# A change to a kernel

A Trainium2 kernel in Tile. Each change is traced through the code before it is run; then its result is given, and at the end why.

## The inputs

From the reference program:

~~~python
kernel_name = 'mk_flamingo_gated_d2_seqx_r4_b9f3e1'
~~~

The reference program's inputs, by name, type and shape:

~~~text
x: float32 [32, 112, 256]
ctx_512: float32 [32, 375, 128]
g_xattn: float32 [2]
g_ffn: float32 [2]
L0_xattn_Wq: float32 [256, 256]
L0_xattn_bq: float32 [256]
L0_xattn_Wk: float32 [128, 256]
L0_xattn_bk: float32 [256]
L0_xattn_Wv: float32 [128, 256]
L0_xattn_bv: float32 [256]
L0_xattn_Wo: float32 [256, 256]
L0_xattn_bo: float32 [256]
L0_ffn_wf: float32 [256, 256]
L0_ffn_uf: float32 [256, 256]
L0_ffn_bf: float32 [256]
L0_ffn_wi: float32 [256, 256]
L0_ffn_ui: float32 [256, 256]
L0_ffn_bi: float32 [256]
L0_ffn_wc: float32 [256, 256]
L0_ffn_uc: float32 [256, 256]
L0_ffn_bc: float32 [256]
L0_ffn_wo: float32 [256, 256]
L0_ffn_uo: float32 [256, 256]
L0_ffn_bo: float32 [256]
L0_ffn_in_c: float32 [256]
L1_xattn_Wq: float32 [256, 1024]
L1_xattn_Wk: float32 [128, 1024]
L1_xattn_Wv: float32 [128, 1024]
L1_xattn_Wo: float32 [1024, 256]
L1_xattn_bo: float32 [256]
L1_ffn_centroids: float32 [64, 256]
L1_ffn_expert_biases: float32 [64]
L1_ffn_Ws_up: float32 [256, 128]
L1_ffn_Ws_down: float32 [128, 256]
L1_ffn_W_up: float32 [64, 256, 128]
L1_ffn_W_down: float32 [64, 128, 256]
~~~

## The kernel

This version passes the check below.

~~~python
from contextlib import ExitStack
import concourse.bass as bass
import concourse.tile as tile
from concourse import mybir
from concourse._compat import with_exitstack
from concourse.masks import make_identity
F32 = mybir.dt.float32
BF16 = mybir.dt.bfloat16
I32 = mybir.dt.int32
AF = mybir.ActivationFunctionType
ALU = mybir.AluOpType
AX = mybir.AxisListType
PSUM = bass.MemoryType.PSUM
DRAM = bass.MemoryType.DRAM
B, S, D = 32, 112, 256
LKV, DC = 375, 128
NH = 16
KC, NKC = 125, 3
G = 4
NG = B // G
GT = G * S
INNER = 1024
E, F, TOPK = 64, 128, 8
NT = B * S
NBLK = (NT * TOPK + 127 * E) // 128
NBLK += NBLK % 2
EW = 2 * F + D
P_SLOT, P_W, P_DST, PW = D, D + 8, D + 16, D + 24
NOWHERE = 1.0e6
EPS = 1e-5
REPLACED = -3.0e38
C_BQ, C_BK, C_BV, C_INC, C_BG = 0, 2, 4, 6, 8
R_BO0, R_BOF, R_BO1, R_EB, R_G = 0, 256, 512, 768, 832
NROW = 836
@with_exitstack
def flamingo_kernel(ctx: ExitStack, tc: tile.TileContext, a: dict, out: bass.AP):
    nc = tc.nc
    const = ctx.enter_context(tc.tile_pool(name="const", bufs=1))
    ident = const.tile([128, 128], F32, tag="ident", name="ident")
    make_identity(nc, ident)
    eps = const.tile([S, 1], F32, tag="eps", name="eps")
    nc.gpsimd.memset(eps, EPS)
    cols = const.tile([128, 14], F32, tag="cols", name="cols")
    nc.sync.dma_start(cols, a["cols"])
    rows = const.tile([S, NROW], F32, tag="rows", name="rows")
    nc.sync.dma_start(rows, a["rows"].partition_broadcast(S))
    tg = const.tile([S, 4], F32, tag="tg", name="tg")
    nc.scalar.activation(tg, rows[:, R_G : R_G + 4], AF.Tanh)
    stats = const.tile([S, B, 2], F32, tag="stats", name="stats")
    ones = const.tile([128, 128], F32, tag="ones", name="ones")
    nc.gpsimd.memset(ones, 1.0)
    ones16 = const.tile([S, S], BF16, tag="ones16", name="ones16")
    nc.gpsimd.memset(ones16, 1.0)
    earlier = const.tile([S, S], F32, tag="earlier", name="earlier")
    nc.gpsimd.affine_select(
        earlier, ones[:S, :S], [[1, S]], ALU.is_gt, 0.0, base=0, channel_multiplier=-1
    )
    earlier16 = const.tile([S, S], BF16, tag="earlier16", name="earlier16")
    nc.vector.tensor_copy(earlier16, earlier)
    e_row32 = const.tile([S, E], I32, tag="e_row32", name="e_row32")
    nc.gpsimd.iota(e_row32, [[NT, E]], base=1, channel_multiplier=0)
    e_row = const.tile([S, E], F32, tag="e_row", name="e_row")
    nc.vector.tensor_copy(e_row, e_row32)
    e_col32 = const.tile([128, 1], I32, tag="e_col32", name="e_col32")
    nc.gpsimd.iota(e_col32, [[0, 1]], base=0, channel_multiplier=1)
    e_col = const.tile([128, 1], F32, tag="e_col", name="e_col")
    nc.vector.tensor_copy(e_col, e_col32)
    place32 = const.tile([S, G, TOPK], I32, tag="place32", name="place32")
    nc.gpsimd.iota(place32, [[S * TOPK, G], [1, TOPK]], base=0, channel_multiplier=TOPK)
    place = const.tile([S, G, TOPK], F32, tag="place", name="place")
    nc.vector.tensor_copy(place, place32)
    seen = const.tile([S, G + 1, E], BF16, tag="seen", name="seen")
    nc.vector.memset(seen[:, G, :], 0.0)
    half = const.tile([S, G], F32, tag="half", name="half")
    nc.gpsimd.memset(half, -0.5)
    cent = const.tile([128, 2, E], F32, tag="cent", name="cent")
    nc.sync.dma_start(cent, a["centT"].rearrange("(c p) e -> p c e", p=128))
    dram = ctx.enter_context(tc.tile_pool(name="dram", bufs=1, space=DRAM))
    xrows = dram.tile([E * NT, PW], F32, tag="xrows", name="xrows")
    yrows = dram.tile([NT * TOPK, D], F32, tag="yrows", name="yrows")
    blank = const.tile([128, PW], F32, tag="blank", name="blank")
    nc.gpsimd.memset(blank, 0.0)
    nc.gpsimd.dma_start(
        xrows.rearrange("(e r) c -> r e c", e=E)[:128],
        blank.unsqueeze(1).to_broadcast([128, E, PW]),
    )
    def disjoint(group, ins):
        tc.declare_no_dep(ins.ins, group=group, reason="other rows")
        tc.add_to_no_dep_group(group, ins.ins)
    xs = [const.tile([S, G, D], F32, tag=f"x{g}", name=f"x{g}") for g in range(NG)]
    small = ctx.enter_context(tc.tile_pool(name="small", bufs=4))
    attention = ExitStack()
    work = attention.enter_context(tc.tile_pool(name="work", bufs=2))
    def row_stats(b):
        st = small.tile([S, 6], F32, tag="bn", name=f"bn_{b}")
        nc.vector.bn_stats(st, xs[b // G][:, b % G, :])
        nc.vector.bn_aggr(stats[:, b, :], st)
    def inverse_std(tag):
        sd = small.tile([S, B], F32, tag="sd", name=f"sd_{tag}", bufs=1)
        nc.scalar.activation(sd, stats[:, :, 1], AF.Sqrt, bias=eps)
        rstd = small.tile([S, B], F32, tag="rstd", name=f"rstd_{tag}", bufs=2)
        nc.vector.reciprocal(rstd, sd)
        return rstd
    def normed_T(g, rstd, dst, psum, tag, pool=None, ptag="mm"):
        xn = (pool or work).tile([S, G, D], F32, tag="xn", name=f"xn_{tag}_{g}")
        for j in range(G):
            b = g * G + j
            nc.vector.tensor_scalar(
                xn[:, j, :], xs[g][:, j, :], stats[:, b, 0:1], rstd[:, b : b + 1],
                ALU.subtract, ALU.mult,
            )
        for c in range(2):
            pt = psum.tile([128, GT], F32, tag=ptag, name=f"ptx_{tag}_{g}_{c}")
            for j in range(G):
                nc.tensor.transpose(
                    pt[:, j * S : (j + 1) * S], xn[:, j, c * 128 : (c + 1) * 128], ident[:S, :S]
                )
            nc.vector.tensor_copy(dst[:, c, :], pt)
    def add_gated(b, branch, gate):
        xb = xs[b // G][:, b % G, :]
        nc.vector.scalar_tensor_tensor(xb, branch, tg[:, gate : gate + 1], xb, ALU.mult, ALU.add)
        row_stats(b)
    def softmax_group(pools, tag, score):
        p = pools["p"].tile([S, G, LKV], F32, tag="p", name=f"p_{tag}")
        nmax = small.tile([S, 4], F32, tag="nmax", name=f"nmax_{tag}")
        tot = small.tile([S, 4], F32, tag="tot", name=f"tot_{tag}")
        for h in range(2):
            ps = pools["ps_s"].tile([S, 2, 512], F32, tag="s", name=f"ps_{tag}_{h}")
            for i in range(2):
                score(2 * h + i, ps[:, i, :LKV])
            nc.vector.tensor_reduce(
                nmax[:, 2 * h : 2 * h + 2], ps[:, :, :LKV], AX.X, ALU.max, negate=True
            )
            for i in range(2):
                j = 2 * h + i
                nc.scalar.activation(
                    p[:, j, :], ps[:, i, :LKV], AF.Exp,
                    bias=nmax[:, j : j + 1], accum_out=tot[:, j : j + 1],
                )
        inv = small.tile([S, 4], F32, tag="inv", name=f"inv_{tag}")
        nc.vector.reciprocal(inv, tot)
        for j in range(4):
            nc.vector.tensor_scalar(p[:, j, :], p[:, j, :], inv[:, j : j + 1], None, ALU.mult)
        return p
    def transposed_group(pools, tag, p, n):
        pT = pools["p"].tile([KC, NKC, 4 * S], F32, tag="pT", name=f"pT_{tag}")
        for kc in range(NKC):
            pt = pools["ps_t"].tile([KC, 4 * S], F32, tag="t", name=f"pt_{tag}_{kc}")
            for j in range(4):
                nc.tensor.transpose(
                    pt[:, j * S : (j + 1) * S], p[:, j, kc * KC : (kc + 1) * KC], ident[:S, :S]
                )
            if (n + kc) % 2:
                nc.scalar.copy(pT[:, kc, :], pt)
            else:
                nc.vector.tensor_copy(pT[:, kc, :], pt)
        return pT
    def output_rows(pools, tag, b, oT, w, nchunk, bias, gate):
        po = pools["ps_m"].tile([S, D], F32, tag="mm", name=f"po_{tag}_{b}")
        for c in range(nchunk):
            nc.tensor.matmul(
                po, oT[:, c, :], w[:, c, :], start=(c == 0), stop=(c == nchunk - 1)
            )
        t = work.tile([S, D], F32, tag="t", name=f"to_{tag}_{b}")
        nc.vector.tensor_tensor(t, po, rows[:, bias : bias + D], ALU.add)
        add_gated(b, t, gate)
    def run_attention(first, second):
        held = None
        for b in range(B):
            for g in range(4):
                p = first(b, g)
                if held is not None:
                    second(*held)
                held = (b, g, p)
        second(*held)
    def route(g, pool, psum):
        t0 = g * G
        rs = small.tile([S, G], F32, tag="rs", name=f"rs_{g}")
        nc.gpsimd.tensor_scalar(rs, stats[:, t0 : t0 + G, 1], EPS, None, ALU.add)
        nc.gpsimd.tensor_tensor(rs, rs, half, ALU.pow)
        row = pool.tile([S, G, PW], F32, tag="row", name=f"row_{g}")
        for j in range(G):
            nc.vector.tensor_scalar(
                row[:, j, :D], xs[g][:, j, :], stats[:, t0 + j, 0:1], rs[:, j : j + 1],
                ALU.subtract, ALU.mult,
            )
        nc.gpsimd.tensor_scalar(
            row[:, :, P_DST : P_DST + 8], place, float(g * GT * TOPK), None, ALU.add
        )
        yield
        xT = pool.tile([128, 2, GT], F32, tag="xTr", name=f"xTr_{g}", bufs=1)
        for c in range(2):
            pt = psum.tile([128, GT], F32, tag="mm", name=f"ptr_{g}_{c}")
            for j in range(G):
                nc.tensor.transpose(
                    pt[:, j * S : (j + 1) * S], row[:, j, c * 128 : (c + 1) * 128], ident[:S, :S]
                )
            nc.vector.tensor_copy(xT[:, c, :], pt)
        yield
        pa = psum.tile([S, G, E], F32, tag="mm", name=f"pa_{g}")
        for j in range(G):
            for k in range(2):
                nc.tensor.matmul(
                    pa[:, j, :], xT[:, k, j * S : (j + 1) * S], cent[:, k, :],
                    start=(k == 0), stop=(k == 1),
                )
        def mat(name, dtype=F32):
            return pool.tile([S, G, E], dtype, tag=name, name=f"{name}_{g}", bufs=1)
        w, biased, rest, chosen, slot = (
            mat("w"), mat("biased"), mat("rest"), mat("chosen", BF16), mat("slot")
        )
        nc.scalar.activation(w, pa, AF.Exp, scale=-1.0)
        nc.vector.tensor_tensor(
            biased, pa, rows[:, R_EB : R_EB + E].unsqueeze(1).to_broadcast([S, G, E]), ALU.add
        )
        yield
        nc.vector.tensor_scalar(w, w, 1.0, None, ALU.add)
        nc.vector.reciprocal(w, w)
        top = small.tile([S, G, TOPK], F32, tag="top", name=f"top_{g}")
        for j in range(G):
            nc.vector.max(top[:, j, :], biased[:, j, :])
            nc.vector.match_replace(rest[:, j, :], top[:, j, :], biased[:, j, :], REPLACED)
        nc.vector.tensor_tensor(chosen, rest, biased, ALU.not_equal)
        nc.vector.tensor_tensor(w, w, chosen, ALU.mult)
        nc.gpsimd.tensor_copy(seen[:, 0, :], seen[:, G, :])
        for j in range(G):
            nc.gpsimd.tensor_tensor(
                seen[:, j + 1, :], seen[:, j, :], chosen[:, j, :], ALU.add
            )
        yield
        tot = small.tile([S, G], F32, tag="wtot", name=f"wtot_{g}")
        nc.vector.tensor_reduce(tot, w, AX.X, ALU.add)
        nc.vector.tensor_scalar(tot, tot, 1e-8, None, ALU.add)
        nc.vector.reciprocal(tot, tot)
        nc.vector.tensor_tensor(w, w, tot.unsqueeze(2).to_broadcast([S, G, E]), ALU.mult)
        pr = psum.tile([S, G, E], F32, tag="mm", name=f"pr_{g}")
        for j in range(G):
            nc.tensor.matmul(pr[:, j, :], earlier16, chosen[:, j, :], start=True, stop=False)
            nc.tensor.matmul(pr[:, j, :], ones16, seen[:, j, :], start=False, stop=True)
        nc.vector.tensor_tensor(
            slot, pr, e_row.unsqueeze(1).to_broadcast([S, G, E]), ALU.add
        )
        nc.vector.tensor_tensor(slot, slot, chosen, ALU.mult)
        yield
        slots = small.tile([S, G, TOPK], F32, tag="slots", name=f"slots_{g}")
        at = small.tile([S, G, TOPK], I32, tag="at", name=f"at_{g}")
        for j in range(G):
            nc.vector.max(slots[:, j, :], slot[:, j, :])
            pick = pool.tile([S, TOPK, E], F32, tag="pick", name=f"pick_{g}_{j}")
            nc.vector.tensor_tensor(
                pick, slot[:, j, :].unsqueeze(1).to_broadcast([S, TOPK, E]),
                slots[:, j, :].unsqueeze(2).to_broadcast([S, TOPK, E]), ALU.is_equal,
            )
            nc.vector.tensor_tensor(
                pick, pick, w[:, j, :].unsqueeze(1).to_broadcast([S, TOPK, E]), ALU.mult
            )
            nc.vector.tensor_reduce(row[:, j, P_W : P_W + 8], pick, AX.X, ALU.add)
            nc.vector.tensor_scalar(
                row[:, j, P_SLOT : P_SLOT + 8], slots[:, j, :], -1.0, None, ALU.add
            )
            nc.vector.tensor_scalar(at[:, j, :], slots[:, j, :], -1.0, None, ALU.add)
            for k in range(TOPK):
                disjoint("xrows", nc.gpsimd.indirect_dma_start(
                    out=xrows[:, :],
                    out_offset=bass.IndirectOffsetOnAxis(ap=at[:, j, k : k + 1], axis=0),
                    in_=row[:, j, :], in_offset=None,
                    bounds_check=E * NT - 1, oob_is_err=False,
                ))
            yield
    with ExitStack() as att:
        cpool = att.enter_context(tc.tile_pool(name="ctxT", bufs=1))
        cts = [cpool.tile([DC, G, LKV], F32, tag=f"c{g}", name=f"c{g}") for g in range(NG)]
        with ExitStack() as ph:
            wp = ph.enter_context(tc.tile_pool(name="w0", bufs=1))
            wq = wp.tile([128, 2, D], F32, tag="wq", name="wq0")
            wk = wp.tile([DC, D], F32, tag="wk", name="wk0")
            wv = wp.tile([DC, 2 * D], F32, tag="wv", name="wv0")
            wo = wp.tile([128, 2, D], F32, tag="wo", name="wo0")
            for g in range(NG):
                nc.sync.dma_start(
                    xs[g], a["x"][g * G : (g + 1) * G].rearrange("b s d -> s b d")
                )
                if g == 0:
                    nc.sync.dma_start(wq, a["wq0"].rearrange("(c p) m -> p c m", p=128))
                    nc.sync.dma_start(wk, a["wk0"])
                    nc.sync.dma_start(cts[0], a["ctxT"][:, 0:G, :])
                    nc.sync.dma_start(wv, a["wv0"])
                    nc.sync.dma_start(wo, a["wo0"].rearrange("(c p) m -> p c m", p=128))
            for g in range(1, NG):
                nc.sync.dma_start(cts[g], a["ctxT"][:, g * G : (g + 1) * G, :])
            par = wp.tile([128, 2], F32, tag="par", name="par")
            nc.vector.tensor_reduce(
                par, ident.rearrange("p (a r j) -> p r a j", r=2, j=16), AX.XY, ALU.add
            )
            nc.vector.tensor_scalar(par, par, 0.25, None, ALU.mult)
            pools = {
                "p": ph.enter_context(tc.tile_pool(name="p0", bufs=2)),
                "kv": ph.enter_context(tc.tile_pool(name="kv0", bufs=2)),
                "ps_s": ph.enter_context(tc.tile_pool(name="ps_s0", bufs=2, space=PSUM)),
                "ps_t": ph.enter_context(tc.tile_pool(name="ps_t0", bufs=2, space=PSUM)),
                "ps_m": ph.enter_context(tc.tile_pool(name="ps_m0", bufs=2, space=PSUM)),
            }
            kvp, ps_m = pools["kv"], pools["ps_m"]
            for b in range(B):
                row_stats(b)
            rstd = inverse_std("a0")
            live = {}
            def queries0(g):
                xT = kvp.tile([128, 2, GT], F32, tag="xT", name=f"xTa_{g}", bufs=1)
                normed_T(g, rstd, xT, ps_m, "a0")
                qm = kvp.tile([128, 2, 2, GT], F32, tag="qm", name=f"qm_{g}")
                for c in range(2):
                    pq = ps_m.tile([128, GT], F32, tag="mm", name=f"pq0_{g}_{c}")
                    for k in range(2):
                        nc.tensor.matmul(
                            pq, wq[:, k, c * 128 : (c + 1) * 128], xT[:, k, :],
                            start=(k == 0), stop=(k == 1),
                        )
                    for r in range(2):
                        nc.vector.tensor_scalar(
                            qm[:, c, r, :], pq, cols[:, C_BQ + c : C_BQ + c + 1],
                            par[:, r : r + 1], ALU.add, ALU.mult,
                        )
                live["q"] = qm
            def keys0(b):
                ct = cts[b // G][:, b % G, :]
                kT = kvp.tile([128, 2, LKV], F32, tag="kT", name=f"kT0_{b}")
                for c in range(2):
                    pk = ps_m.tile([128, LKV], F32, tag="mm", name=f"pk0_{b}_{c}")
                    nc.tensor.matmul(
                        pk, wk[:, c * 128 : (c + 1) * 128], ct, start=True, stop=True
                    )
                    nc.scalar.activation(
                        kT[:, c, :], pk, AF.Identity, bias=cols[:, C_BK + c : C_BK + c + 1]
                    )
                v = kvp.tile([KC, NKC, 2 * D], F32, tag="v", name=f"v0_{b}")
                for kc in range(NKC):
                    pv = ps_m.tile([KC, 2 * D], F32, tag="mm", name=f"pv0_{b}_{kc}")
                    nc.tensor.matmul(
                        pv, ct[:, kc * KC : (kc + 1) * KC], wv, start=True, stop=True
                    )
                    nc.scalar.copy(v[:, kc, :], pv)
                oT = kvp.tile([128, 2, S], F32, tag="oT", name=f"oT0_{b}")
                live[b] = (kT, v, oT)
            def first0(b, g):
                if g == 0:
                    if b % G == 0:
                        queries0(b // G)
                    keys0(b)
                kT, qm, j0 = live[b][0], live["q"], (b % G) * S
                def score(j, dst):
                    h = 4 * g + j
                    c, r0 = h // 8, 32 * (h // 2 % 4)
                    nc.tensor.matmul(
                        dst, qm[r0 : r0 + 32, c, h % 2, j0 : j0 + S], kT[r0 : r0 + 32, c, :],
                        start=True, stop=True,
                    )
                return softmax_group(pools, f"a0_{b}_{g}", score)
            def second0(b, g, p):
                _, v, oT = live[b]
                pT = transposed_group(pools, f"a0_{b}_{g}", p, g)
                po = ps_m.tile([128, S], F32, tag="mm", name=f"pav0_{b}_{g}")
                c, base = g // 2, 64 * (g % 2)
                for i in range(2):
                    dst = po[base + 32 * i : base + 32 * i + 32, :]
                    for r in range(2):
                        j = 2 * i + r
                        h = 4 * g + j
                        for kc in range(NKC):
                            nc.tensor.matmul(
                                dst, v[:, kc, 32 * h : 32 * h + 32],
                                pT[:, kc, j * S : (j + 1) * S],
                                start=(r == 0 and kc == 0), stop=(r == 1 and kc == NKC - 1),
                            )
                nc.vector.tensor_scalar(
                    oT[base : base + 64, c, :], po[base : base + 64, :],
                    cols[base : base + 64, C_BV + c : C_BV + c + 1], None, ALU.add,
                )
                if g == 3:
                    output_rows(pools, "a0", b, oT, wo, 2, R_BO0, 0)
                    del live[b]
            run_attention(first0, second0)
        with ExitStack() as ph:
            wp = ph.enter_context(tc.tile_pool(name="wr", bufs=1))
            wg = wp.tile([128, 2, 3 * D], F32, tag="wg", name="wg")
            ug = wp.tile([128, 2, 3 * D], F32, tag="ug", name="ug")
            wot = wp.tile([128, 2, D], F32, tag="wot", name="wot")
            uot = wp.tile([128, 2, D], F32, tag="uot", name="uot")
            for dst, name in ((wg, "wg"), (ug, "ug"), (wot, "wot"), (uot, "uot")):
                nc.sync.dma_start(dst, a[name].rearrange("(c p) m -> p c m", p=128))
            rp = ph.enter_context(tc.tile_pool(name="r", bufs=2))
            ps_g = ph.enter_context(tc.tile_pool(name="ps_g", bufs=2, space=PSUM))
            ps_m = ph.enter_context(tc.tile_pool(name="ps_mr", bufs=2, space=PSUM))
            rstd = inverse_std("r")
            xTs = []
            def norm_r(g):
                xT = wp.tile([128, 2, GT], F32, tag=f"xT{g}", name=f"xTr_{g}")
                normed_T(g, rstd, xT, ps_m, "r")
                xTs.append(xT)
            def from_x(t):
                ps = []
                for q in range(3):
                    pg = ps_g.tile([128, 2, S], F32, tag=f"g{q}", name=f"pg{q}_{t}")
                    for m in range(2):
                        for k in range(2):
                            nc.tensor.matmul(
                                pg[:, m, :], wg[:, k, q * D + m * 128 : q * D + m * 128 + 128],
                                xTs[t // G][:, k, (t % G) * S : (t % G + 1) * S],
                                start=(m == 0 and k == 0), stop=False, skip_group_check=True,
                            )
                    ps.append(pg)
                return ps
            cT = rp.tile([128, 2, S], F32, tag="c", name="c_init")
            nc.vector.tensor_copy(
                cT, cols[:, C_INC : C_INC + 2].unsqueeze(2).to_broadcast([128, 2, S])
            )
            norm_r(0)
            ps = from_x(0)
            for t in range(B):
                if t % G == 0 and t // G + 1 < NG:
                    norm_r(t // G + 1)
                gates = []
                for q in range(3):
                    for m in range(2):
                        for k in range(2):
                            nc.tensor.matmul(
                                ps[q][:, m, :],
                                ug[:, k, q * D + m * 128 : q * D + m * 128 + 128], cT[:, k, :],
                                start=False, stop=(m == 1 and k == 1), skip_group_check=True,
                            )
                    gt = rp.tile([128, 2, S], F32, tag=f"gate{q}", name=f"gate{q}_{t}")
                    for m in range(2):
                        nc.scalar.activation(
                            gt[:, m, :], ps[q][:, m, :], AF.Tanh if q == 0 else AF.Sigmoid,
                            bias=cols[:, C_BG + 2 * q + m : C_BG + 2 * q + m + 1],
                        )
                    gates.append(gt)
                if t + 1 < B:
                    ps = from_x(t + 1)
                tanh_g, sig_i, sig_f = gates
                nc.vector.tensor_tensor(tanh_g, tanh_g, sig_i, ALU.mult)
                nc.vector.tensor_tensor(sig_f, sig_f, cT, ALU.mult)
                cT = rp.tile([128, 2, S], F32, tag="c", name=f"c_{t}")
                nc.vector.tensor_tensor(cT, tanh_g, sig_f, ALU.add)
            pc = ps_m.tile([S, D], F32, tag="mm", name="pc")
            for k in range(2):
                nc.tensor.matmul(pc, cT[:, k, :], uot[:, k, :], start=(k == 0), stop=(k == 1))
            cterm = rp.tile([S, D], F32, tag="cterm", name="cterm", bufs=1)
            nc.vector.tensor_tensor(cterm, pc, rows[:, R_BOF : R_BOF + D], ALU.add)
            for t in range(B):
                po = ps_m.tile([S, D], F32, tag="mm", name=f"ph_{t}")
                for k in range(2):
                    nc.tensor.matmul(
                        po, xTs[t // G][:, k, (t % G) * S : (t % G + 1) * S], wot[:, k, :],
                        start=(k == 0), stop=(k == 1),
                    )
                h = work.tile([S, D], F32, tag="t", name=f"h_{t}")
                nc.vector.tensor_tensor(h, po, cterm, ALU.add)
                nc.scalar.activation(h, h, AF.Tanh)
                add_gated(t, h, 2)
        with ExitStack() as ph:
            wp = ph.enter_context(tc.tile_pool(name="w1", bufs=1))
            wq = wp.tile([128, 2, INNER], F32, tag="wq", name="wq1")
            wk = wp.tile([DC, INNER], F32, tag="wk", name="wk1")
            wv = wp.tile([DC, INNER], F32, tag="wv", name="wv1")
            wo = wp.tile([128, 8, D], F32, tag="wo", name="wo1")
            nc.sync.dma_start(wq, a["wq1"].rearrange("(c p) m -> p c m", p=128))
            nc.sync.dma_start(wk, a["wk1"])
            nc.sync.dma_start(wv, a["wv1"])
            nc.sync.dma_start(wo, a["wo1"].rearrange("(c p) m -> p c m", p=128))
            pools = {
                "p": ph.enter_context(tc.tile_pool(name="p1", bufs=2)),
                "kv": ph.enter_context(tc.tile_pool(name="kv1", bufs=2)),
                "ps_s": ph.enter_context(tc.tile_pool(name="ps_s1", bufs=2, space=PSUM)),
                "ps_t": ph.enter_context(tc.tile_pool(name="ps_t1", bufs=2, space=PSUM)),
                "ps_m": ph.enter_context(tc.tile_pool(name="ps_m1", bufs=2, space=PSUM)),
            }
            kvp, ps_m = pools["kv"], pools["ps_m"]
            rtp = ph.enter_context(tc.tile_pool(name="route", bufs=1))
            rstd = inverse_std("a1")
            live = {}
            def queries1(b):
                if b % G == 0:
                    xT = kvp.tile([128, 2, GT], F32, tag="xT", name=f"xTb_{b}")
                    normed_T(b // G, rstd, xT, ps_m, "a1")
                    live["x"] = xT
                xT, t0 = live["x"], (b % G) * S
                qT = kvp.tile([128, 8, 2 * S], F32, tag="qT", name=f"qT1_{b}")
                for c in range(8):
                    pq = ps_m.tile([128, 2 * S], F32, tag="mm", name=f"pq1_{b}_{c}")
                    for k in range(2):
                        nc.tensor.matmul(
                            pq, wq[:, k, c * 128 : (c + 1) * 128], xT[:, k, t0 : t0 + 2 * S],
                            start=(k == 0), stop=(k == 1),
                        )
                    nc.vector.tensor_scalar(qT[:, c, :], pq, 0.125, None, ALU.mult)
                live["q"] = qT
            def first1(b, g):
                if g == 0:
                    if b % 2 == 0:
                        queries1(b)
                    live[b] = kvp.tile([128, 8, S], F32, tag="oT", name=f"oT1_{b}")
                ct = cts[b // G][:, b % G, :]
                kT = kvp.tile([128, 2, LKV], F32, tag="kT", name=f"kT1_{b}_{g}")
                for i in range(2):
                    c = 2 * g + i
                    pk = ps_m.tile([128, LKV], F32, tag="mm", name=f"pk1_{b}_{c}")
                    nc.tensor.matmul(
                        pk, wk[:, c * 128 : (c + 1) * 128], ct, start=True, stop=True
                    )
                    nc.scalar.copy(kT[:, i, :], pk)
                v = kvp.tile([KC, NKC, 256], F32, tag="v", name=f"v1_{b}_{g}")
                for kc in range(NKC):
                    pv = ps_m.tile([KC, 256], F32, tag="mm", name=f"pv1_{b}_{g}_{kc}")
                    nc.tensor.matmul(
                        pv, ct[:, kc * KC : (kc + 1) * KC], wv[:, g * 256 : (g + 1) * 256],
                        start=True, stop=True,
                    )
                    if kc == 1:
                        nc.vector.tensor_copy(v[:, kc, :], pv)
                    else:
                        nc.scalar.copy(v[:, kc, :], pv)
                qT, j0 = live["q"], (b % 2) * S
                def score(j, dst):
                    i, r0 = j // 2, 64 * (j % 2)
                    nc.tensor.matmul(
                        dst, qT[r0 : r0 + 64, 2 * g + i, j0 : j0 + S], kT[r0 : r0 + 64, i, :],
                        start=True, stop=True,
                    )
                return v, softmax_group(pools, f"a1_{b}_{g}", score)
            def second1(b, g, vp):
                v, p = vp
                pT = transposed_group(pools, f"a1_{b}_{g}", p, g)
                oT = live[b]
                po = ps_m.tile([128, 2, S], F32, tag="mm", name=f"pav1_{b}_{g}")
                for j in range(4):
                    r0 = 64 * (j % 2)
                    for kc in range(NKC):
                        nc.tensor.matmul(
                            po[r0 : r0 + 64, j // 2, :], v[:, kc, 64 * j : 64 * j + 64],
                            pT[:, kc, j * S : (j + 1) * S],
                            start=(kc == 0), stop=(kc == NKC - 1),
                        )
                nc.vector.tensor_copy(oT[:, 2 * g : 2 * g + 2, :], po)
                if g == 3:
                    output_rows(pools, "a1", b, oT, wo, 8, R_BO1, 1)
                    del live[b]
                    if b % G == G - 1:
                        routing.append(route(b // G, rtp, ps_m))
                for r in routing:
                    next(r, None)
            routing = []
            run_attention(first1, second1)
            for _ in routing[-1]:
                pass
    attention.close()
    moe = ExitStack()
    wp = moe.enter_context(tc.tile_pool(name="we", bufs=1))
    su = wp.tile([128, 2, F], F32, tag="su", name="su")
    sdn = wp.tile([F, D], F32, tag="sdn", name="sdn")
    nc.sync.dma_start(su, a["ws_up"].rearrange("(c p) f -> p c f", p=128))
    nc.sync.dma_start(sdn, a["ws_down"])
    wall = wp.tile([128, E * EW], F32, tag="wall", name="wall")
    w_of = wall.rearrange("p (e c) -> p e c", c=EW)
    for i in range(0, E, 8):
        nc.scalar.dma_start(
            w_of[:, i : i + 8, : 2 * F], a["w_up"][:, i : i + 8].rearrange("p e k f -> p e (k f)")
        )
        nc.scalar.dma_start(w_of[:, i : i + 8, 2 * F :], a["w_down"][:, i : i + 8])
    ps_x = moe.enter_context(tc.tile_pool(name="ps_x", bufs=2, space=PSUM))
    ps_h = moe.enter_context(tc.tile_pool(name="ps_h", bufs=2, space=PSUM))
    ps_v = moe.enter_context(tc.tile_pool(name="ps_v", bufs=2, space=PSUM))
    ps_y = moe.enter_context(tc.tile_pool(name="ps_y", bufs=2, space=PSUM))
    w_at = wp.tile([128, NBLK], I32, tag="w_at", name="w_at")
    x_at = wp.tile([128, NBLK], I32, tag="x_at", name="x_at")
    first = wp.tile([128, NBLK], F32, tag="first", name="first")
    nowhere = wp.tile([128, NBLK], F32, tag="nowhere", name="nowhere")
    tables = ExitStack()
    ep = tables.enter_context(tc.tile_pool(name="tables", bufs=1))
    count = ep.tile([128, NBLK], I32, tag="count", name="count")
    nc.gpsimd.iota(count, [[128, NBLK]], base=0, channel_multiplier=0)
    steps = ep.tile([128, NBLK], F32, tag="steps", name="steps")
    nc.vector.tensor_copy(steps, count)
    pc = ps_x.tile([E, 1], F32, tag="x", name="pc_n")
    nc.tensor.matmul(pc, seen[:, G, :], ones16[:, 0:1], start=True, stop=True)
    n_e = ep.tile([E, 1], F32, tag="n_e", name="n_e")
    nc.vector.tensor_copy(n_e, pc)
    above = ep.tile([E, NT // 128], F32, tag="above", name="above", bufs=1)
    nc.vector.tensor_scalar(above, steps[:E, : NT // 128], n_e, None, ALU.is_lt)
    blocks = ep.tile([E, 1], F32, tag="blocks", name="blocks", bufs=1)
    nc.vector.tensor_reduce(blocks, above, AX.X, ALU.add)
    pb = ps_x.tile([E, 1], F32, tag="x", name="pb_before")
    nc.tensor.matmul(pb, earlier[:E, :E], blocks, start=True, stop=True)
    before = ep.tile([E, 2], F32, tag="before", name="before", bufs=1)
    nc.vector.tensor_copy(before[:, 0:1], pb)
    nc.vector.tensor_tensor(before[:, 1:2], before[:, 0:1], blocks, ALU.add)
    nc.vector.tensor_scalar(before, before, 128.0, None, ALU.mult)
    is_e = ep.tile([E, NBLK], F32, tag="is_e", name="is_e", bufs=1)
    past = ep.tile([E, NBLK], F32, tag="past", name="past", bufs=1)
    nc.vector.tensor_scalar(is_e, steps[:E], before[:, 0:1], None, ALU.is_ge)
    nc.vector.tensor_scalar(past, steps[:E], before[:, 1:2], None, ALU.is_ge)
    nc.vector.tensor_tensor(is_e, is_e, past, ALU.subtract)
    base = ep.tile([E, 4], F32, tag="base", name="base")
    nc.vector.tensor_scalar(base[:, 0:1], e_col[:E], float(EW), None, ALU.mult)
    nc.vector.tensor_scalar(base[:, 1:2], e_col[:E], float(NT), None, ALU.mult)
    nc.vector.tensor_copy(base[:, 2:3], before[:, 0:1])
    nc.vector.tensor_copy(base[:, 3:4], n_e)
    of = []
    for i in range(4):
        wide = ep.tile([E, 128], F32, tag=f"wide{i}", name=f"wide_{i}")
        nc.vector.tensor_scalar(wide, ones[:E], base[:, i : i + 1], None, ALU.mult)
        pg = ps_x.tile([128, NBLK], F32, tag="x", name=f"pg_{i}")
        nc.tensor.matmul(pg, wide, is_e, start=True, stop=True)
        if i == 0:
            nc.vector.tensor_copy(w_at, pg)
        else:
            t = ep.tile([128, NBLK], F32, tag=f"of{i}", name=f"of_{i}")
            nc.vector.tensor_copy(t, pg)
            of.append(t)
    region, start, n_of = of
    nc.vector.tensor_tensor(start, steps, start, ALU.subtract)
    nc.vector.tensor_scalar(first, n_of, -128.0, None, ALU.add)
    nc.vector.tensor_tensor(first, first, start, ALU.min)
    nc.vector.tensor_scalar(first, first, 0.0, None, ALU.max)
    pos = ep.tile([128, NBLK], F32, tag="pos", name="pos")
    nc.vector.tensor_scalar(pos, first, e_col, None, ALU.add)
    nc.vector.tensor_tensor(first, first, region, ALU.add)
    nc.vector.tensor_copy(x_at, first)
    nc.vector.tensor_scalar(first, first, e_col, None, ALU.add)
    nc.vector.tensor_tensor(start, pos, start, ALU.is_lt)
    nc.vector.tensor_tensor(nowhere, pos, n_of, ALU.is_ge)
    nc.vector.tensor_tensor(nowhere, nowhere, start, ALU.max)
    nc.vector.tensor_scalar(nowhere, nowhere, NOWHERE + 1, -1.0, ALU.mult, ALU.add)
    tables.close()
    shared = ExitStack()
    ep = shared.enter_context(tc.tile_pool(name="shared", bufs=2))
    rstd = inverse_std("e")
    for g in range(NG):
        xT = ep.tile([128, 2, GT], F32, tag="xT", name=f"xTe_{g}", bufs=1)
        normed_T(g, rstd, xT, ps_x, "e", ep, "x")
        pu = ps_h.tile([F, GT], F32, tag="h", name=f"pu_{g}")
        for k in range(2):
            nc.tensor.matmul(pu, su[:, k, :], xT[:, k, :], start=(k == 0), stop=(k == 1))
        h = ep.tile([F, GT], F32, tag="hs", name=f"hs_{g}")
        nc.scalar.activation(h, pu, AF.Sigmoid)
        nc.vector.tensor_tensor(h, pu, h, ALU.mult)
        for j in range(0, G, 2):
            po = ps_y.tile([S, 2, D], F32, tag="y", name=f"pos_{g}_{j}")
            for i in range(2):
                nc.tensor.matmul(
                    po[:, i, :], h[:, (j + i) * S : (j + i + 1) * S], sdn, start=True, stop=True
                )
            xb = xs[g][:, j : j + 2, :]
            nc.vector.scalar_tensor_tensor(xb, po, tg[:, 3:4], xb, ALU.mult, ALU.add)
    shared.close()
    ep = moe.enter_context(tc.tile_pool(name="blocks", bufs=2))
    live = {}
    def rows_in(n):
        x = ep.tile([128, 2, PW], F32, tag="xblk", name=f"xblk_{n}", bufs=4)
        for i in range(2):
            at = nc.sync.value_load(
                x_at[0:1, 2 * n + i : 2 * n + i + 1], min_val=0, max_val=E * NT - 128
            )
            nc.sync.dma_start(x[:, i, :], xrows[bass.ds(at, 128), :])
        mine = small.tile([128, 2, 8], F32, tag="mine", name=f"mine_{n}")
        nc.vector.tensor_tensor(
            mine, x[:, :, P_SLOT : P_SLOT + 8],
            first[:, 2 * n : 2 * n + 2].unsqueeze(2).to_broadcast([128, 2, 8]), ALU.is_equal,
        )
        both = small.tile([128, 2, 2, 8], F32, tag="both", name=f"both_{n}")
        nc.vector.tensor_tensor(
            both, x[:, :, P_W : P_W + 16].rearrange("p i (a k) -> p i a k", k=8),
            mine.unsqueeze(2).to_broadcast([128, 2, 2, 8]), ALU.mult,
        )
        own = small.tile([128, 2, 2], F32, tag="own", name=f"own_{n}", bufs=8)
        nc.vector.tensor_reduce(own, both, AX.X, ALU.add)
        dst = small.tile([128, 2], F32, tag="dst", name=f"dst_{n}")
        nc.vector.tensor_tensor(dst, own[:, :, 1], nowhere[:, 2 * n : 2 * n + 2], ALU.max)
        dst32 = small.tile([128, 2], I32, tag="dst32", name=f"dst32_{n}", bufs=8)
        nc.vector.tensor_scalar(dst32, dst, NOWHERE, None, ALU.min)
        live[n] = [x, own, dst32]
    def turned(n):
        x = live[n][0]
        px = ps_x.tile([128, 2, 2, 128], F32, tag="x", name=f"px_{n}")
        for i in range(2):
            for k in range(2):
                nc.tensor.transpose(px[:, i, k, :], x[:, i, k * 128 : (k + 1) * 128], ident)
        xT = ep.tile([128, 2, 2, 128], F32, tag="xbT", name=f"xbT_{n}")
        nc.scalar.copy(xT, px)
        live[n].append(xT)
    def up(n):
        own, xT = live[n][1], live[n][3]
        ph = ps_h.tile([128, 2, F], F32, tag="h", name=f"ph_{n}")
        ats = []
        for i in range(2):
            at = nc.tensor.value_load(
                w_at[0:1, 2 * n + i : 2 * n + i + 1], min_val=0, max_val=(E - 1) * EW
            )
            ats.append(at)
            for k in range(2):
                nc.tensor.matmul(
                    ph[:, i, :], xT[:, i, k, :], wall[:, bass.ds(at + k * F, F)],
                    start=(k == 0), stop=(k == 1),
                )
        s = ep.tile([128, 2, F], F32, tag="s", name=f"s_{n}")
        nc.scalar.activation(s, ph, AF.Sigmoid)
        h = ep.tile([128, 2, F], F32, tag="h", name=f"h_{n}")
        for i in range(2):
            nc.vector.scalar_tensor_tensor(
                h[:, i, :], ph[:, i, :], own[:, i, 0:1], s[:, i, :], ALU.mult, ALU.mult
            )
        live[n] += [h, ats]
    def hidden_turned(n):
        h = live[n][4]
        pv = ps_v.tile([F, 2, 128], F32, tag="v", name=f"pv_{n}")
        for i in range(2):
            nc.tensor.transpose(pv[:, i, :], h[:, i, :], ident)
        hT = ep.tile([F, 2, 128], F32, tag="hT", name=f"hT_{n}")
        nc.vector.tensor_copy(hT, pv)
        live[n].append(hT)
    def down(n):
        _, _, dst32, _, _, ats, hT = live.pop(n)
        py = ps_y.tile([128, 2, D], F32, tag="y", name=f"py_{n}")
        for i in range(2):
            nc.tensor.matmul(
                py[:, i, :], hT[:, i, :], wall[:, bass.ds(ats[i] + 2 * F, D)],
                start=True, stop=True,
            )
        y = ep.tile([128, 2, D], F32, tag="yblk", name=f"yblk_{n}", bufs=4)
        if n % 2:
            nc.scalar.copy(y, py)
        else:
            nc.vector.tensor_copy(y, py)
        for i in range(2):
            disjoint("yrows", nc.gpsimd.indirect_dma_start(
                out=yrows[:, :],
                out_offset=bass.IndirectOffsetOnAxis(ap=dst32[:, i : i + 1], axis=0),
                in_=y[:, i, :], in_offset=None,
                bounds_check=NT * TOPK - 1, oob_is_err=False,
            ))
    N = NBLK // 2
    order = ExitStack()
    order.enter_context(tc.manual_schedule(engines={nc.tensor.engine, nc.sync.engine}))
    for n in range(N + 3):
        if n == 0:
            rows_in(0)
            rows_in(1)
        if n + 2 < N:
            rows_in(n + 2)
        if n < N:
            turned(n)
        if 0 <= n - 1 < N:
            up(n - 1)
        if 0 <= n - 2 < N:
            hidden_turned(n - 2)
        if 0 <= n - 3 < N:
            down(n - 3)
    order.close()
    moe.close()
    ep = ctx.enter_context(tc.tile_pool(name="sum", bufs=3))
    for b in range(B):
        y = ep.tile([S, TOPK, D], F32, tag="y8", name=f"y8_{b}")
        nc.sync.dma_start(
            y, yrows[b * S * TOPK : (b + 1) * S * TOPK, :].rearrange("(p k) d -> p k d", k=TOPK)
        )
        nc.vector.tensor_tensor(y[:, 0:4], y[:, 0:4], y[:, 4:8], ALU.add)
        nc.vector.tensor_tensor(y[:, 0:2], y[:, 0:2], y[:, 2:4], ALU.add)
        nc.vector.tensor_tensor(y[:, 0], y[:, 0], y[:, 1], ALU.add)
        xb = xs[b // G][:, b % G, :]
        nc.vector.scalar_tensor_tensor(xb, y[:, 0], tg[:, 3:4], xb, ALU.mult, ALU.add)
        if b % G == G - 1:
            g = b // G
            nc.scalar.dma_start(out[g * G : (g + 1) * G].rearrange("b s d -> s b d"), xs[g])
def kernel(**inputs):
    import numpy as np
    import concourse.bacc as bacc
    from concourse.bass_utils import run_bass_kernel_spmd as run
    i = {k: np.asarray(v) for k, v in inputs.items()}
    def col(*names):
        return [i[n].reshape(2, 128).T for n in names]
    wv = i["L0_xattn_Wv"].reshape(DC, NH // 2, 2, 16)
    wv0 = np.zeros((DC, NH // 2, 2, 2, 16), np.float32)
    wv0[:, :, 0, 0] = wv[:, :, 0]
    wv0[:, :, 1, 1] = wv[:, :, 1]
    arrays = {
        "x": i["x"],
        "ctxT": i["ctx_512"].transpose(2, 0, 1),
        "cols": np.concatenate(
            col("L0_xattn_bq", "L0_xattn_bk", "L0_xattn_bv", "L0_ffn_in_c",
                "L0_ffn_bc", "L0_ffn_bi", "L0_ffn_bf"), 1),
        "rows": np.concatenate(
            [i[n] for n in ("L0_xattn_bo", "L0_ffn_bo", "L1_xattn_bo",
                            "L1_ffn_expert_biases", "g_xattn", "g_ffn")]),
        "wq0": i["L0_xattn_Wq"],
        "wk0": i["L0_xattn_Wk"],
        "wv0": wv0.reshape(DC, 2 * D),
        "wo0": i["L0_xattn_Wo"],
        "wg": np.concatenate([i["L0_ffn_wc"].T, i["L0_ffn_wi"].T, i["L0_ffn_wf"].T], 1),
        "ug": np.concatenate([i["L0_ffn_uc"].T, i["L0_ffn_ui"].T, i["L0_ffn_uf"].T], 1),
        "wot": i["L0_ffn_wo"].T,
        "uot": i["L0_ffn_uo"].T,
        "wq1": i["L1_xattn_Wq"],
        "wk1": i["L1_xattn_Wk"],
        "wv1": i["L1_xattn_Wv"],
        "wo1": i["L1_xattn_Wo"],
        "centT": i["L1_ffn_centroids"].T,
        "ws_up": i["L1_ffn_Ws_up"],
        "ws_down": i["L1_ffn_Ws_down"],
        "w_up": i["L1_ffn_W_up"].reshape(E, 2, 128, F).transpose(2, 0, 1, 3),
        "w_down": i["L1_ffn_W_down"].transpose(1, 0, 2),
    }
    arrays = {f"in_{k}": np.ascontiguousarray(v) for k, v in arrays.items()}
    nc = bacc.Bacc("TRN2", target_bir_lowering=False, num_devices=1)
    aps = {
        k[3:]: nc.dram_tensor(k, v.shape, mybir.dt.from_np(v.dtype), kind="ExternalInput").ap()
        for k, v in arrays.items()
    }
    out = nc.dram_tensor("out", (B, S, D), F32, kind="ExternalOutput").ap()
    with tile.TileContext(nc) as tc:
        flamingo_kernel(tc, aps, out)
    return run(nc, [arrays], core_ids=[0]).results[0]["out"]
~~~

## The check

Each version is built for the chip and then run in the instruction-level simulator with its race detector on. The run must end, and the outputs must be finite and agree with the reference within bounds. A version can fail by a data race, a semaphore race, a deadlock, NaN or inf, wrong values, a read of memory that it has not written, or a refusal by the build. The simulator fills memory that was never written with NaN and refuses most reads of bytes that still belong to an earlier tile. Tile gives a tile its slot at its first write; tiles of one tag take their slots in the order in which the code first writes them, while other ready work may be reordered; a deadlock over slots is found when the kernel is built.

## Change 1, to the kernel above

~~~diff
--- before.py
+++ after.py
@@ -468,89 +468,139 @@
             nc.sync.dma_start(wk, a["wk1"])
             nc.sync.dma_start(wv, a["wv1"])
             nc.sync.dma_start(wo, a["wo1"].rearrange("(c p) m -> p c m", p=128))
-            pools = {
-                "p": ph.enter_context(tc.tile_pool(name="p1", bufs=2)),
-                "kv": ph.enter_context(tc.tile_pool(name="kv1", bufs=2)),
-                "ps_s": ph.enter_context(tc.tile_pool(name="ps_s1", bufs=2, space=PSUM)),
-                "ps_t": ph.enter_context(tc.tile_pool(name="ps_t1", bufs=2, space=PSUM)),
-                "ps_m": ph.enter_context(tc.tile_pool(name="ps_m1", bufs=2, space=PSUM)),
-            }
-            kvp, ps_m = pools["kv"], pools["ps_m"]
+            pp = ph.enter_context(tc.tile_pool(name="p1", bufs=2))
+            kvp = ph.enter_context(tc.tile_pool(name="kv1", bufs=2))
+            ps_s = ph.enter_context(tc.tile_pool(name="ps_s1", bufs=4, space=PSUM))
+            ps_t = ph.enter_context(tc.tile_pool(name="ps_t1", bufs=2, space=PSUM))
+            ps_m = ph.enter_context(tc.tile_pool(name="ps_m1", bufs=2, space=PSUM))
             rtp = ph.enter_context(tc.tile_pool(name="route", bufs=1))
             rstd = inverse_std("a1")
-            live = {}
-            def queries1(b):
-                if b % G == 0:
-                    xT = kvp.tile([128, 2, GT], F32, tag="xT", name=f"xTb_{b}")
-                    normed_T(b // G, rstd, xT, ps_m, "a1")
-                    live["x"] = xT
-                xT, t0 = live["x"], (b % G) * S
-                qT = kvp.tile([128, 8, 2 * S], F32, tag="qT", name=f"qT1_{b}")
-                for c in range(8):
-                    pq = ps_m.tile([128, 2 * S], F32, tag="mm", name=f"pq1_{b}_{c}")
-                    for k in range(2):
-                        nc.tensor.matmul(
-                            pq, wq[:, k, c * 128 : (c + 1) * 128], xT[:, k, t0 : t0 + 2 * S],
-                            start=(k == 0), stop=(k == 1),
-                        )
-                    nc.vector.tensor_scalar(qT[:, c, :], pq, 0.125, None, ALU.mult)
-                live["q"] = qT
-            def first1(b, g):
-                if g == 0:
-                    if b % 2 == 0:
-                        queries1(b)
-                    live[b] = kvp.tile([128, 8, S], F32, tag="oT", name=f"oT1_{b}")
+            xTs, qTs, kTs, vs, ps, pTs, outs = {}, {}, {}, {}, {}, {}, {}
+            routing = []
+            def turned1(g):
+                xTs[g] = kvp.tile([128, 2, GT], F32, tag="xT", name=f"xTb_{g}", bufs=1)
+                normed_T(g, rstd, xTs[g], ps_m, "a1")
+            def queries1(h, c):
+                if c == 0:
+                    qTs[h] = kvp.tile([128, 8, 2 * S], F32, tag="qT", name=f"qT1_{h}")
+                xT, t0 = xTs[h // 2], h % 2 * 2 * S
+                pq = ps_m.tile([128, 2 * S], F32, tag="mm", name=f"pq1_{h}_{c}")
+                for k in range(2):
+                    nc.tensor.matmul(
+                        pq, wq[:, k, c * 128 : (c + 1) * 128], xT[:, k, t0 : t0 + 2 * S],
+                        start=(k == 0), stop=(k == 1),
+                    )
+                nc.vector.tensor_scalar(qTs[h][:, c, :], pq, 0.125, None, ALU.mult)
+            def keys1(n):
+                b, g = n // 4, n % 4
                 ct = cts[b // G][:, b % G, :]
-                kT = kvp.tile([128, 2, LKV], F32, tag="kT", name=f"kT1_{b}_{g}")
+                kT = kTs[n] = kvp.tile([128, 2, LKV], F32, tag="kT", name=f"kT1_{n}")
                 for i in range(2):
                     c = 2 * g + i
-                    pk = ps_m.tile([128, LKV], F32, tag="mm", name=f"pk1_{b}_{c}")
+                    pk = ps_m.tile([128, LKV], F32, tag="mm", name=f"pk1_{n}_{i}")
                     nc.tensor.matmul(
                         pk, wk[:, c * 128 : (c + 1) * 128], ct, start=True, stop=True
                     )
                     nc.scalar.copy(kT[:, i, :], pk)
-                v = kvp.tile([KC, NKC, 256], F32, tag="v", name=f"v1_{b}_{g}")
+            def values1(n):
+                b, g = n // 4, n % 4
+                ct = cts[b // G][:, b % G, :]
+                v = vs[n] = kvp.tile([KC, NKC, 256], F32, tag="v", name=f"v1_{n}")
+                for lo, m in ((0, 2), (2, 1)):
+                    pv = ps_m.tile([KC, m, 256], F32, tag="mm", name=f"pv1_{n}_{lo}")
+                    for i in range(m):
+                        nc.tensor.matmul(
+                            pv[:, i, :], ct[:, (lo + i) * KC : (lo + i + 1) * KC],
+                            wv[:, g * 256 : (g + 1) * 256], start=True, stop=True,
+                        )
+                    if m == 1:
+                        nc.vector.tensor_copy(v[:, lo : lo + m, :], pv)
+                    else:
+                        nc.scalar.copy(v[:, lo : lo + m, :], pv)
+            def scores1(n):
+                b, g = n // 4, n % 4
+                kT, qT, j0 = kTs.pop(n), qTs[b // 2], b % 2 * S
+                p = ps[n] = pp.tile([S, G, LKV], F32, tag="p", name=f"p_a1_{n}")
+                nmax = small.tile([S, 4], F32, tag="nmax", name=f"nmax_a1_{n}")
+                tot = small.tile([S, 4], F32, tag="tot", name=f"tot_a1_{n}")
+                inv = small.tile([S, 4], F32, tag="inv", name=f"inv_a1_{n}")
+                for j in range(4):
+                    i, r0 = j // 2, 64 * (j % 2)
+                    sc = ps_s.tile([S, LKV], F32, tag="s", name=f"ps_a1_{n}_{j}")
+                    nc.tensor.matmul(
+                        sc, qT[r0 : r0 + 64, 2 * g + i, j0 : j0 + S], kT[r0 : r0 + 64, i, :],
+                        start=True, stop=True,
+                    )
+                    nc.vector.tensor_reduce(nmax[:, j : j + 1], sc, AX.X, ALU.max, negate=True)
+                    nc.scalar.activation(
+                        p[:, j, :], sc, AF.Exp,
+                        bias=nmax[:, j : j + 1], accum_out=tot[:, j : j + 1],
+                    )
+                nc.vector.reciprocal(inv, tot)
+                for j in range(4):
+                    nc.vector.tensor_scalar(
+                        p[:, j, :], p[:, j, :], inv[:, j : j + 1], None, ALU.mult
+                    )
+            def turn1(n):
+                p = ps.pop(n)
+                pT = pTs[n] = pp.tile([KC, NKC, 4 * S], F32, tag="pT", name=f"pT_a1_{n}")
                 for kc in range(NKC):
-                    pv = ps_m.tile([KC, 256], F32, tag="mm", name=f"pv1_{b}_{g}_{kc}")
-                    nc.tensor.matmul(
-                        pv, ct[:, kc * KC : (kc + 1) * KC], wv[:, g * 256 : (g + 1) * 256],
-                        start=True, stop=True,
-                    )
-                    if kc == 1:
-                        nc.vector.tensor_copy(v[:, kc, :], pv)
+                    pt = ps_t.tile([KC, 4 * S], F32, tag="t", name=f"pt_a1_{n}_{kc}")
+                    for j in range(4):
+                        nc.tensor.transpose(
+                            pt[:, j * S : (j + 1) * S], p[:, j, kc * KC : (kc + 1) * KC],
+                            ident[:S, :S],
+                        )
+                    if (n + kc) % 2:
+                        nc.scalar.copy(pT[:, kc, :], pt)
                     else:
-                        nc.scalar.copy(v[:, kc, :], pv)
-                qT, j0 = live["q"], (b % 2) * S
-                def score(j, dst):
-                    i, r0 = j // 2, 64 * (j % 2)
-                    nc.tensor.matmul(
-                        dst, qT[r0 : r0 + 64, 2 * g + i, j0 : j0 + S], kT[r0 : r0 + 64, i, :],
-                        start=True, stop=True,
-                    )
-                return v, softmax_group(pools, f"a1_{b}_{g}", score)
-            def second1(b, g, vp):
-                v, p = vp
-                pT = transposed_group(pools, f"a1_{b}_{g}", p, g)
-                oT = live[b]
-                po = ps_m.tile([128, 2, S], F32, tag="mm", name=f"pav1_{b}_{g}")
-                for j in range(4):
-                    r0 = 64 * (j % 2)
+                        nc.vector.tensor_copy(pT[:, kc, :], pt)
+            def values_of(n):
+                b, g = n // 4, n % 4
+                pT, v = pTs.pop(n), vs.pop(n)
+                if g == 0:
+                    outs[b] = kvp.tile([128, 8, S], F32, tag="oT", name=f"oT1_{b}")
+                po = ps_m.tile([128, 2, S], F32, tag="mm", name=f"pav1_{n}")
+                for i in range(2):
                     for kc in range(NKC):
-                        nc.tensor.matmul(
-                            po[r0 : r0 + 64, j // 2, :], v[:, kc, 64 * j : 64 * j + 64],
-                            pT[:, kc, j * S : (j + 1) * S],
-                            start=(kc == 0), stop=(kc == NKC - 1),
-                        )
-                nc.vector.tensor_copy(oT[:, 2 * g : 2 * g + 2, :], po)
-                if g == 3:
-                    output_rows(pools, "a1", b, oT, wo, 8, R_BO1, 1)
-                    del live[b]
-                    if b % G == G - 1:
-                        routing.append(route(b // G, rtp, ps_m))
+                        for r in range(2):
+                            j = 2 * i + r
+                            nc.tensor.matmul(
+                                po[64 * r : 64 * r + 64, i, :], v[:, kc, 64 * j : 64 * j + 64],
+                                pT[:, kc, j * S : (j + 1) * S],
+                                start=(kc == 0), stop=(kc == NKC - 1),
+                            )
+                nc.vector.tensor_copy(outs[b][:, 2 * g : 2 * g + 2, :], po)
+            pools = {"ps_m": ps_m}
+            order = ph.enter_context(tc.manual_schedule(engines={nc.tensor.engine}))
+            turned1(0)
+            for c in range(8):
+                queries1(0, c)
+            keys1(0)
+            values1(0)
+            for n in range(4 * B + 3):
+                b, g = n // 4, n % 4
+                if n < 4 * B:
+                    scores1(n)
+                if n + 1 < 4 * B:
+                    keys1(n + 1)
+                if 0 <= n - 1 < 4 * B:
+                    turn1(n - 1)
+                if n + 1 < 4 * B:
+                    values1(n + 1)
+                if 0 <= n - 2 < 4 * B:
+                    values_of(n - 2)
+                h, c = n // 8 + 1, n % 8
+                if h < B // 2:
+                    if c == 0 and h % 2 == 0:
+                        turned1(h // 2)
+                    queries1(h, c)
                 for r in routing:
                     next(r, None)
-            routing = []
-            run_attention(first1, second1)
+                if g == 2 and b >= 1:
+                    output_rows(pools, "a1", b - 1, outs.pop(b - 1), wo, 8, R_BO1, 1)
+                    if b % G == 0:
+                        routing.append(route(b // G - 1, rtp, ps_m))
             for _ in routing[-1]:
                 pass
     attention.close()
~~~

### Trace

1. The hunk, in order:
   - The `pools` dict becomes separate pools. `ps_s1` goes to `bufs=4` with tiles `[S, LKV]`; `ps_t1` and `ps_m1` keep 2; `p1` and `kv1` keep `bufs=2`.
   - `queries1` is split per column chunk `c`, with `turned1` feeding it; `xT` gets `bufs=1`.
   - `first1` splits into `keys1(n)`, `values1(n)` and `scores1(n)`, with `n = 4*b + g`. `values1` packs two key chunks into one PSUM tile.
   - `second1` splits into `turn1(n)` and `values_of(n)`; the matmul order becomes `kc` outside, `r` inside.
   - `run_attention` is replaced by a loop over `n` in `range(4 * B + 3)`, under `tc.manual_schedule(engines={nc.tensor.engine})`. `output_rows` and `route` move to `g == 2` of the following sequence.

2. PSUM space. Scores are 375 fp32 = 1500 B, one padded bank each: 4 + 2 + 2 = 8 banks. `pv` at `[KC, 2, 256]` is 512 fp32 = 2048 B, exactly one bank. The Trainium skill, page "PSUM — Partial Sum Buffer", gives 8 banks of 2 KiB per partition, so the total is exactly full and fits.

3. Accumulation flags in `values_of`. For `i=0` the order is `kc` 0..2 with `r` 0 and 1 alternating, onto partitions 0-63 and 64-127 of one bank. Two groups are open at once, but in different quadrants. The `i=1` groups open after the `i=0` groups have closed, so clearing the bits loses nothing that is still to be added. The same PSUM page states that a zero region is bank × quadrants written and that groups in different quadrants are independent. This closes.

4. Operands. `qT[r0 : r0 + 64, ...]` and `kT[r0 : r0 + 64, i, :]` start together at 0 or 64. `nc.vector.tensor_reduce(nmax[:, j : j + 1], sc, AX.X, ALU.max, negate=True)` reads one PSUM input on VectorE. The exponent's bias `nmax[:, j : j + 1]` is written just before it. `inv` is read after `reciprocal(inv, tot)`. Nothing is unwritten here.

5. Trip indices. With B = 32, `n` runs 0..130. `scores1` runs for 0..127, `turn1` at 1..128 and `values_of` at 2..129. `output_rows` runs at `g == 2 and b >= 1`: n=6 emits sequence 0, after `values_of(3)` at n=5; n=130 gives b=32 and emits sequence 31, after `values_of(127)` at n=129. Group 7 joins `routing` at n=130 and is drained by `for _ in routing[-1]`. Every dict key exists when popped.

6. Lifetimes against two slots, for the tags other than `v`.
   - `kT`: `scores1(n)` reads kT_n, then `keys1(n+1)` writes the next. At most two live.
   - `p`: `scores1(n)` writes p_n while p_{n-1} waits for `turn1(n-1)`. Two live.
   - `pT`: `turn1(n-1)` writes pT_{n-1} while pT_{n-2} waits for `values_of(n-2)`. Two live.
   - `qT`: half h is written while h-1 is read. Two live.
   - `xT`, one slot: xT for group 1 is first written at n=8; the last reader of group 0 is `queries1(1, 7)` at n=7. It is released in time.
   - `oT`: sequence b starts at n=4b+2, and b-1 is read by `output_rows` in that same trip, so two live.

7. The `v` tag: `v = vs[n] = kvp.tile([KC, NKC, 256], F32, tag="v", name=f"v1_{n}")` has no `bufs`, so two slots. Its writers are `nc.scalar.copy(v[:, lo : lo + m, :], pv)` and `nc.vector.tensor_copy(v[:, lo : lo + m, :], pv)`. Its last reader is `values_of(n)`, which comes in trip n+2. Its write is in trip n-1 by `values1(n + 1)`. At steady trip n, v_{n-2}, v_{n-1} and v_n are all still unread when v_{n+1} is written: four tiles want two slots. Does something let this merely stall, instead of blocking for ever?

8. First trips by hand.
   - Prologue: `values1(0)` takes slot 0 for v_0.
   - n=0: `values1(1)` takes slot 1 for v_1. `values_of(-2)` is skipped. `queries1(1, 0)` runs with h=1.
   - n=1: `scores1(1)`, `keys1(2)` and `turn1(0)`, then `values1(2)`. Its two matmul tiles, `pv1_2_0` and `pv1_2_2`, take both slots of `ps_m` tag `mm`. The ScalarE copy of `pv1_2_0` is the first write of v_2, which needs slot 0. That slot belongs to v_0, whose readers are the matmuls of `values_of(0)`.
   - `values_of(-1)` is skipped. Next in TensorE order comes `queries1(1, 1)`: its `pq` is the next `mm` tile and needs the slot of `pv1_2_0`.
   - n=2: only here, after more TensorE work, does `values_of(0)` appear.

9. The cycle. `pq1_1_1` on TensorE waits for `pv1_2_0` to be released. That waits for `nc.scalar.copy(v[:, 0:2, :], pv)`, which waits for v_0's slot. That waits for `values_of(0)`, which sits behind `pq1_1_1` on TensorE. Could TensorE take `values_of(0)` early? `tc.manual_schedule(engines={nc.tensor.engine})` is there to keep its order as written. Even without it, `pav1_0` is itself a tile of tag `mm`, first written after `pq1_1_1` in code order, so it cannot take an `mm` slot ahead of it. Could the other pv slot serve? `pv1_2_2` is also copied into v_2 and waits on the same slot. Both `mm` slots are pinned.

10. The deleted code for comparison: `run_attention` issued `first(b, g)` and then `second(*held)`, so the reader of v_{n-1} followed the write of v_n directly, with two live. The new lag of two trips plus one of prefetch takes this margin away while `kv1` stays at `bufs=2`.

11. Remaining places. `turned1(1)` at n=8 reads `xs[1]`, long before `add_gated` of sequence 4 at n=22, and statistics are updated only later. `route` is appended after the group's fourth `output_rows`. No fault is seen here.

12. Weighing. Steps 2 to 6 close. The cycle in steps 8 and 9 is certain on every schedule and is met in trip n=1, before any output of this phase. It is a deadlock over slots, found at build as the check says. The forecast is a deadlock from `v` with two slots against a three-trip lifetime, with both `mm` banks pinned.

Verdict before the run: it deadlocks (chance of passing: 3 in 100).

### Result

The version deadlocked.

~~~text
DeadlockException: Deadlock detected!
Tile xn_a1_3_13732 (needed by I-13733, InstTensorScalarPtr from kernel.py::108) is waiting for a slot of tag 'xn' of pool 'work' (bufs=2); all of that tag's slots are held by xn_a1_1_10830, xn_a1_2_12218.
Tile v1_2_10265 (needed by I-10269, InstTensorCopy from kernel.py::519) is waiting for a slot of tag 'v' of pool 'kv1' (bufs=2); all of that tag's slots are held by v1_0_10161, v1_1_10201.
Tile pq1_1_1_10273 (needed by I-10274, InstMatmult from kernel.py::489) is waiting for a slot of tag 'mm' of pool 'ps_m1' (bufs=2); all of that tag's slots are held by pv1_2_0_10266, pv1_2_2_10270.
If the tiles on a line above must be live at the same time, raise bufs= for their tag or give some of them another tag.
  line 869, in kernel: with tile.TileContext(nc) as tc:
~~~

## Trying a fix

Steps 7 to 9 found it: `v1_2_10265` waits while `v1_0_10161` and `v1_1_10201` hold tag `v` (bufs=2), and `pq1_1_1_10273` waits behind `pv1_2_0_10266` and `pv1_2_2_10270`. The `xn_a1_3_13732` line follows from the same halt of TensorE. Four live `v` tiles need four slots.

~~~diff
--- before.py
+++ after.py
@@ -506,5 +506,5 @@
                 b, g = n // 4, n % 4
                 ct = cts[b // G][:, b % G, :]
-                v = vs[n] = kvp.tile([KC, NKC, 256], F32, tag="v", name=f"v1_{n}")
+                v = vs[n] = kvp.tile([KC, NKC, 256], F32, tag="v", name=f"v1_{n}", bufs=4)
                 for lo, m in ((0, 2), (2, 1)):
                     pv = ps_m.tile([KC, m, 256], F32, tag="mm", name=f"pv1_{n}_{lo}")
~~~

With four slots, v_{n+1} takes the slot of v_{n-3}, read one trip earlier; every other tag's reuse also follows its last read in code order. Two more slots cost 6144 bytes per partition. The phase then counts about 209300 bytes, below both 208 KiB and the expert phase's roughly 210800, which already fits. The thin space margin and the interleaved groups in `values_of`, never yet run, remain the risks. Chance of passing: 87 in 100.

The patched version passed the check.

The run confirms that four `v` slots remove the deadlock, and that the space fits and the interleaved groups in `values_of` give right values in the simulator; the patched version was not run on a chip. It does not confirm the byte totals themselves. The patch cures the fault for the check and adds no order. It gives up 6144 bytes per partition and keeps every part of the change.

## Why change 1 failed

The deciding rule comes from the check's text and the message: a tile gets its slot at its first write and, if all of that tag's slots are held, waits until an earlier tile of its tag is released. With the TensorE order fixed, the last reader of the oldest tile must not stand behind work that waits, directly or through another tile, for that slot. Before the change, `run_attention` called `second(*held)` for one group before `first` of the group after next, so two `v` slots were enough.

On a chip. The build stops while the instructions are being ordered, so no program exists and nothing reaches a chip.

The trace in hindsight. The forecast was right, by the right cause. Steps 7 to 9 decided it.

Step 10 is false in "the reader of v_{n-1} followed the write of v_n directly". In the old `first1`, the scores and softmax of n came after the write of v_n, and `second(*held)` only then. Its count of two live holds.

Step 9's fallback, that `pav1_0` comes after `pq1_1_1` in tag order, rests on the stated first-write rule and holds. Step 6's `xT` order holds too, and the patched version keeps it. The patched version settles the doubts on PSUM space, accumulation and the remaining lifetimes in the simulator.

To carry over. When a loop is re-pipelined with its TensorE order fixed, count for every tag the tiles written before the oldest one's last reader in written order, and compare with `bufs`; then check whether the stalled write pins slots that the reader itself, or work ahead of it, needs.
